# A change to a kernel

A Trainium2 kernel in raw Bass. Each change is traced through the code before it is run; then its result is given, and at the end why.

## The inputs

From the reference program:

~~~python
kernel_name = 'mk_seq_postln_d1_jaxref_r4_386a6e'
_drawn_inputs = setup_inputs
def setup_inputs(seed: int=0):
    np.random.seed(seed)
    _w = jnp.asarray
    def _L0_attn_setup():
        import jax, jax.numpy as jnp
        import numpy as np
        B, N, D = (2, 1024, 512)
        H, DH, W = (8, 128, 128)
        SCALE = 8.0
        def _l2norm(t):
            return t / jnp.maximum(jnp.linalg.norm(t, axis=-1, keepdims=True), 1e-12)
        key = jax.random.key(seed)
        ks = jax.random.split(key, 5)
        return {'x': jax.random.normal(ks[0], (B, N, D), jnp.float32), 'Wq': jax.random.normal(ks[1], (H * DH, D), jnp.float32) * 0.02, 'Wkv': jax.random.normal(ks[2], (2 * H * DH, D), jnp.float32) * 0.02, 'q_scale': jnp.ones((DH,), jnp.float32), 'k_scale': jnp.ones((DH,), jnp.float32), 'Wg': jax.random.normal(ks[3], (H, D), jnp.float32) * 0.02, 'bg': jnp.zeros((H,), jnp.float32), 'Wo': jax.random.normal(ks[4], (D, H * DH), jnp.float32) * 0.02}
    _L0_attn_in = _L0_attn_setup()
    def _L0_ffn_setup():
        import jax, jax.numpy as jnp
        import numpy as np
        B, S, DIM = (2, 512, 512)
        INTER = 256
        E = 8
        K = 2
        N_SHARED = 1
        ROUTE_SCALE = 1.0
        key = jax.random.key(seed)
        ks = jax.random.split(key, 8)
        s_in = 1.0 / np.sqrt(DIM)
        s_hid = 1.0 / np.sqrt(INTER)
        return {'x': jax.random.normal(ks[0], (B, S, DIM), dtype=jnp.float32), 'gate_w': jax.random.normal(ks[1], (E, DIM), dtype=jnp.float32) * s_in, 'w1': jax.random.normal(ks[2], (E, INTER, DIM), dtype=jnp.float32) * s_in, 'w2': jax.random.normal(ks[3], (E, DIM, INTER), dtype=jnp.float32) * s_hid, 'w3': jax.random.normal(ks[4], (E, INTER, DIM), dtype=jnp.float32) * s_in, 'ws1': jax.random.normal(ks[5], (N_SHARED * INTER, DIM), dtype=jnp.float32) * s_in, 'ws2': jax.random.normal(ks[6], (DIM, N_SHARED * INTER), dtype=jnp.float32) * s_hid, 'ws3': jax.random.normal(ks[7], (N_SHARED * INTER, DIM), dtype=jnp.float32) * s_in}
    _L0_ffn_in = _L0_ffn_setup()
    _d = {'L0_attn_x': _L0_attn_in['x'], 'L0_attn_Wq': _L0_attn_in['Wq'], 'L0_attn_Wkv': _L0_attn_in['Wkv'], 'L0_attn_q_scale': _L0_attn_in['q_scale'], 'L0_attn_k_scale': _L0_attn_in['k_scale'], 'L0_attn_Wg': _L0_attn_in['Wg'], 'L0_attn_bg': _L0_attn_in['bg'], 'L0_attn_Wo': _L0_attn_in['Wo'], 'L0_ffn_gate_w': _L0_ffn_in['gate_w'], 'L0_ffn_w1': _L0_ffn_in['w1'], 'L0_ffn_w2': _L0_ffn_in['w2'], 'L0_ffn_w3': _L0_ffn_in['w3'], 'L0_ffn_ws1': _L0_ffn_in['ws1'], 'L0_ffn_ws2': _L0_ffn_in['ws2'], 'L0_ffn_ws3': _L0_ffn_in['ws3']}
    _x0 = _d['L0_attn_x']
    _d['L0_attn_x'] = jax.random.normal(jax.random.fold_in(jax.random.key(seed), 1), (4, 1024, 512), dtype=_x0.dtype)
    del _x0
    return _d
def setup_inputs(seed=0):
    import zlib
    import numpy as np
    out = dict(_drawn_inputs(seed))
    spreads = {'L0_attn_q_scale': (1.0, 0.6), 'L0_attn_k_scale': (1.0, 0.6), 'L0_attn_bg': (0.0, 0.8)}
    factors = {'L0_attn_Wq': 2.705, 'L0_attn_Wg': 5.837}
    for name, (base, spread) in spreads.items():
        noise = np.random.default_rng([zlib.crc32(name.encode()), seed]).standard_normal(out[name].shape)
        drawn = base * np.exp(spread * noise) if base else spread * noise
        out[name] = jnp.asarray(drawn.astype(out[name].dtype))
    for name, factor in factors.items():
        out[name] = (out[name] * factor).astype(out[name].dtype)
    return out
~~~

## The kernel

This version passes the check below. Parts that the changes do not touch are left out, as marked.

~~~python
from contextlib import ExitStack
import concourse.bass as bass
from concourse import mybir
ALU = mybir.AluOpType
ACT = mybir.ActivationFunctionType
F32 = mybir.dt.float32
F32R = mybir.dt.float32r
BF16 = mybir.dt.bfloat16
U32 = mybir.dt.uint32
I32 = mybir.dt.int32
AX_X = mybir.AxisListType.X
P = 128
D = 512
DC = D // P
H = 8
T = 4096
NT = T // P
BLOCKS = 8
E = 8
I = 256
# ... lines 21 to 25 left out
NX = (2 * T + E * (P - 1)) // P
NX += NX % 2
S1 = 12
G = 2
NG = NT // G
SLOTS = E * T + NX * P
NQ = NX + NT
NCOL = 3 * H * P + H + E
DG = D + E
NSC = 2 * NT
RS = 24
def block_kernel(nc, x, xT, wqkvT, woT, wo, wgT, bg, qs, ks, gateT, w13T, w2T, out):
    x2_d = nc.dram_tensor("x2_d", [T, D], F32, kind="Internal").ap()
    slot_d = nc.dram_tensor("slot_d", [SLOTS, 2], F32, kind="Internal").ap()
    eo_d = nc.dram_tensor("eo_d", [2 * T + 4 * P, D], F32, kind="Internal").ap()
    zero_d = nc.dram_tensor("zero_d", [P, D], F32, kind="Internal").ap()
    with ExitStack() as ctx:
# ... lines 43 to 118 left out
        flag = sbuf(sa, "flag", [P, NT // 2])
# ... lines 120 to 135 left out
        zs = sbuf(s3, "zs", [P, NT - S1, D])
# ... lines 137 to 168 left out
        idx_u = sbuf(sb, "idx_u", [P, NX], U32)
        dst_u = sbuf(sb, "dst_u", [P, NX], U32)
# ... lines 171 to 179 left out
        idxc = sbuf(sb, "idxc", [P, E, 1], U32)
        dstc = sbuf(sb, "dstc", [P, E, 1], U32)
# ... lines 182 to 240 left out
        x2_out = [sem(f"x2_out{i}") for i in range(2)]
        rt = sem("rt")
# ... lines 243 to 255 left out
        idx_s = sem("idx_s")
# ... lines 257 to 269 left out
        idxc_s = sem("idxc_s")
        dstc_s = sem("dstc_s")
# ... lines 272 to 282 left out
        eo_out = [sem(f"eo_out{i}") for i in range(4)]
# ... lines 284 to 299 left out
        PROJ = ["q0", "k0", "q1", "k1", "v0", "v1", "v2"]
        QKV_COLS = {"q0": 0, "k0": H * P, "q1": GRP, "k1": H * P + GRP, "v0": 2 * H * P, "v1": 2 * H * P + GRP,
                    "v2": 2 * H * P + GRP + GRP // 2}
        QKV_WIDTH = {"v1": GRP // 2, "v2": GRP // 2 + H + E}
        PROJ_QK = ["q0", "k0", "q1", "k1"]
        W_LOADS = ["q0", "k0", "q1", "k1", "v0", "v1"]
# ... lines 306 to 308 left out
        FIRST_BANK = {"q0": bank[0], "k0": bank[1], "q1": bank[2], "k1": bank[3], "v0": bank[4], "v1": bank[5], "v2": psY}
# ... lines 310 to 317 left out
        def settled(eng):
            eng.sem_inc(turns[eng.engine], 1)
        def stages(s, middle):
            return (middle or s < NT), (middle or 1 <= s <= NT), (middle or s >= 2)
        def kind(q):
            return None if q < 0 or q >= NQ else "ex" if S1 <= q < S1 + NX else "sh"
        def row(q, q0):
            return q - S1 if kind(q0) == "ex" else q if q0 < S1 else q - NX
        def interior(q):
            return S1 + 4 <= q < S1 + NX - 4
        def taken(q, q0):
            return (res_s2 if kind(q0) == "sh" else wres_s), row(q, q0) + 1
        def stored(q, q0):
            return (eo_out if kind(q0) == "sh" else exo_out)[q0 % 4], 4 * (row(q, q0) - q0 % 4) + 16
        def result(q0):
            return eo[:, q0 % 4, :] if q0 % 4 < 2 else eo_b[:, q0 % 4 - 2, :]
        def place(q0):
            return (q0 + 2) % 4 if kind(q0) == "ex" else row(q0, q0) % 5
        def rows_of(q0):
            b = place(q0)
            return bx[:, b, :] if b < 4 else bx2[:, b - 4, :]
        def landed(q, q0):
            if kind(q0) == "ex":
                return bxg_in[place(q0)], 4 * (row(q, q0) - q0 % 4) + 16
            return bx_in[place(q0)], 16 * (row(q, q0) // 5 + 1)
        def place_free(q, q0):
            if kind(q0) == "ex" and q0 >= S1 + 4:
                return tx_s, q - 3
            before = max(p for p in range(q0) if place(p) == place(q0))
            return tx_s, before + 1
        def tile_steps(eng, step):
            for q in range(3, S1 + 8):
                step(q, q)
            with eng.Fori((S1 + 8) // 4, (S1 + NX - 4) // 4) as i:
                for k in range(4):
                    step(4 * i + k, S1 + 8 + k)
            for q in range(S1 + NX - 4, NQ + 1):
                step(q, q)
        PAIRS = NT // 2
        FIRST = S1 + NX
        SLOT_Q = S1 - 3
# ... lines 359 to 361 left out
        EARLY = S1 // 2
# ... lines 363 to 365 left out
        assert all(c < EARLY or at >= 2 * c + 2 - S1 for c, at in zip(ORDER, AT))
# ... lines 367 to 369 left out
        def z_of(n):
            c = ORDER[n]
            return ga[:, n % 4, :, :] if c < EARLY else zs[:, 2 * c - S1:2 * c - S1 + 2, :]
# ... lines 373 to 375 left out
        def _(sp):
# ... lines 377 to 385 left out
            def load(q, q0):
                sp.dma_start(rows_of(q0), x2_d[row(q, q0) * P:(row(q, q0) + 1) * P, :]).then_inc(bx_in[place(q0)], 16)
            def store_rows(w, par):
                sp.wait_ge(x2_s, w + 1)
                settled(sp)
                for dst in (x2_d, eo_d):
                    sp.dma_start(dst[bass.ds(w * P, P), :], xr[:, par, 0:D]).then_inc(x2_out[par], 16)
                sp.dma_start(eo_d[bass.ds(w * P + T, P), :], zero_d).then_inc(zero_out, 16)
            def step(s, j, middle=False, group=None):
                par = j % 2
                proj_on, attn_on, out_on = stages(s, middle)
                if middle or s + 1 < NT:
                    if middle or s >= 1:
                        sp.wait_ge(x_lo, s)
                        settled(sp)
                    sp.dma_start(xt[:, 1 - par, :, :],
                                 xT[:, bass.ds((s + 1) * P, P)].rearrange("(c p) n -> p c n", p=P))\
                      .then_inc(xt_in[1 - par], 16)
                if not middle and s == 2:
                    sp.wait_ge(zero_in, 16)
                    for k in range(4):
                        sp.dma_start(eo_d[2 * T + k * P:2 * T + (k + 1) * P, :], zero_d).then_inc(zero_out, 16)
                if out_on:
                    store_rows(s - 2, par)
                if middle or s >= 2:
                    sp.wait_ge(x2_out[par], 32 * (s // 2) if not middle else 16 * (s - par))
                    settled(sp)
                sp.dma_start(xr[:, par, 0:D], x[bass.ds(s * P, P), :]).then_inc(xr_in[par], 16)
# ... lines 414 to 426 left out
            sp.wait_ge(proj, 7 * NT)
            sp.wait_ge(x_lo, NT + 1)
            sp.wait_ge(ss_s, 4 * NT)
# ... lines 430 to 432 left out
            sp.wait_ge(sim_s, 4 * NT)
            sp.dma_start(sh2_raw[:, :, :], w2T[E, :, :].rearrange("(c p) n -> p c n", p=P)).then_inc(sh2_in, 16)
            load(3, 3)
            store_rows(NT - 2, 0)
# ... lines 437 to 439 left out
            store_rows(NT - 1, 1)
            sp.wait_ge(wo_s, 2 * NT)
            load(4, 4)
            def load_second(q, q0):
                b = q0 % 2
                if q0 >= S1 + 2:
                    sp.wait_ge(w2_lo, row(q, q0) - 1)
                    settled(sp)
                e = nc.values_load(expert_of[0:1, bass.ds(row(q, q0), 1)], engines=[mybir.EngineType.SP], min_val=0,
                                   max_val=E - 1, skip_runtime_bounds_check_because="it is a count cut off at E - 1")
                sp.dma_start(w2_raw[:, b, :, :],
                             w2T[bass.ds(e, 1), :, :].rearrange("a (c p) n -> p (a c) n", p=P)).then_inc(w2_in[b], 16)
            def load_pair(n):
# ... lines 453 to 455 left out
                for dst, src in ((ga, eo_d), (gb, eo_d[T:2 * T, :])):
# ... lines 457 to 469 left out
            def step(q, q0):
                par = q0 % 2
                if q0 + 1 == S1:
                    sp.wait_ge(experts_s, 1)
                if kind(q0 + 1) == "ex":
                    load_second(q + 1, q0 + 1)
                for k in ((5, 6) if q0 == 3 else (q0 + 3,)):
                    if kind(k) == "sh":
                        sp.wait_ge(*place_free(k, k))
# ... lines 479 to 492 left out
            for q in o_out:
                sp.wait_ge(q, 16 * NT // 2)
        @block.gpsimd
        def _(pool):
            def split_x(s, par, first=False):
# ... lines 498 to 500 left out
                settled(pool)
# ... lines 502 to 522 left out
            for i in range(0, NT // 2, BLOCKS // 2):
                pool.memset(flag[:, i:i + 1], BIG).then_inc(consts, 1)
            pool.wait_ge(w_lo, 2)
            pool.memset(kTh[:, 1, :, :].bitcast(F32), 0.0)
            pool.memset(kTl[:, 1, :, :].bitcast(F32), 0.0).then_inc(kv_clear, 1)
            def group_constants():
                pool.iota(rec[:, :, :, 0], pattern=[[P, G], [T, 2]], base=0, channel_multiplier=1,
                          allow_small_or_imprecise_dtypes=True).then_inc(rec_id, 1)
                pool.iota(rec_last[:, :, :, 0], pattern=[[P, G], [T, 2]], base=T - G * P, channel_multiplier=1,
                          allow_small_or_imprecise_dtypes=True).then_inc(route_const, 1)
                pool.memset(tri[:, :], 1.0).then_inc(route_const, 1)
                pool.memset(ones[:, :], 1.0).then_inc(route_const, 1)
                pool.iota(rev[:, :], pattern=[[-1, E]], base=E, channel_multiplier=0,
                          allow_small_or_imprecise_dtypes=True).then_inc(route_const, 1)
                pool.iota(e_base[:, :], pattern=[[T, E]], base=0, channel_multiplier=0,
                          allow_small_or_imprecise_dtypes=True).then_inc(route_const, 1)
                pool.iota(carry[:, :], pattern=[[T, E]], base=0, channel_multiplier=0,
                          allow_small_or_imprecise_dtypes=True).then_inc(route_const, 1)
                pool.wait_ge(route_const, 6)
                pool.affine_select(out=tri[:, :], in_=tri[:, :], compare_op=ALU.is_ge, fill=0.0, base=-1,
                                   pattern=[[1, P]], channel_multiplier=-1).then_inc(route_const, 1)
            def table_constants():
                pool.wait_ge(wo_s, 2 * NT)
                pool.iota(jx[:, :, :], pattern=[[1, NX], [0, E]], base=0, channel_multiplier=0,
                          allow_small_or_imprecise_dtypes=True).then_inc(b_const, 1)
                pool.memset(ones_e[:, :], 1.0).then_inc(b_const, 1)
                pool.iota(jp[:, :], pattern=[[0, E]], base=0, channel_multiplier=1,
                          allow_small_or_imprecise_dtypes=True).then_inc(b_const, 1)
                pool.iota(jp128[:, :], pattern=[[0, NX // 4], [P, 4]], base=0, channel_multiplier=1,
                          allow_small_or_imprecise_dtypes=True).then_inc(b_const, 1)
            def slots_at(g):
                return routed(g, RS - 2 if isinstance(g, int) and g == NG - 1 else RS)
            def scatter_records(g, tiles):
                last = isinstance(g, int) and g == NG - 1
                slots, records = (slot_last, rec_last) if last else (slot_u, rec)
                pool.wait_ge(rt, slots_at(g))
                if not last:
                    pool.wait_ge(rec_id, g + 1)
                settled(pool)
                for t in tiles:
                    for k in range(2):
                        pool.indirect_dma_start(out=slot_d,
                                                out_offset=bass.IndirectOffsetOnAxis(slots[:, k, t:t + 1], 0),
                                                in_=records[:, t, k, :], in_offset=None).then_inc(scat, 16)
            def next_ids(g):
                pool.wait_ge(scat, 32 * G * (g + 1))
                settled(pool)
                pool.tensor_scalar(rec[:, :, :, 0], rec[:, :, :, 0], float(G * P), None, ALU.add).then_inc(rec_id, 1)
            def power(n, first=False):
                pool.wait_ge(ssmax_s, n + 1)
                if not first:
                    pool.wait_ge(scaled, n)
                pool.tensor_tensor(rnorm[:, :], ssmax[:, :], nhalf[:, :], ALU.pow).then_inc(rn_s, 1)
            def normalise(u, g):
                pool.wait_ge(gs_s, 2 * u + g + 1)
                pool.wait_ge(exp_s, 2 * u + g + 1)
                pool.tensor_tensor(pp[:, g * HPG:(g + 1) * HPG, :], pp[:, g * HPG:(g + 1) * HPG, :],
                                   gs[:, g * HPG:(g + 1) * HPG].unsqueeze(2).to_broadcast([P, HPG, 2 * P]),
                                   ALU.mult).then_inc(pn_s, 1)
            def row_power(w):
                pool.wait_ge(ve_s, w + 1)
                pool.tensor_tensor(rstd[:, :], vareps[:, :], nhalf[:, 0:1], ALU.pow).then_inc(rstd_s, 1)
            def step(s, j, middle=False, group=None):
                par = j % 2
                proj_on, attn_on, out_on = stages(s, middle)
                power(4 * s, first=(not middle and s == 0))
                if out_on:
                    row_power(s - 2)
                power(4 * s + 1)
                if attn_on:
                    normalise(s - 1, 0)
                power(4 * s + 2)
                if attn_on:
                    normalise(s - 1, 1)
                power(4 * s + 3)
                if middle or s + 1 < NT:
                    split_x(s + 1, 1 - par, first=(not middle and s == 0))
                if not middle and s == 1:
                    group_constants()
                if j == 0 and middle:
                    next_ids(group - 1)
                if j == 1 and group is not None:
# ... lines 605 to 610 stand in the diff
            normalise(NT - 1, 0)
            row_power(NT - 2)
            normalise(NT - 1, 1)
            next_ids(NG - 3)
# ... lines 615 to 621 stand in the diff
                pool.indirect_dma_start(out=slot_t[0:NX, :], out_offset=None, in_=slot_d.rearrange("(r c) a -> r (c a)", c=P),
# ... lines 623 to 640 stand in the diff
                settled(pool)
                if q0 == S1:
                    pool.wait_ge(zero_out, 16 * (NT + 4))
                    for i in eo_out:
# ... lines 645 to 656 stand in the diff
                pool.tensor_tensor(r, r, nhalf[:, 0:1], ALU.pow).then_inc(frs, 1)
            def add_pair(n):
                b = n % 4
                pool.wait_ge(g_in[b], 32 * (n // 4) + 32)
                pool.tensor_tensor(ga[:, b, :, :], ga[:, b, :, :], gb[:, b, :, :], ALU.add).then_inc(gab_s, 1)
            def pair_power(n):
                b = n % 2
                pool.wait_ge(fmv, 2 * n + 2)
                if n >= 2:
                    pool.wait_ge(o_s, 2 * n - 2)
                pool.tensor_scalar(rs2[:, b, :], mv2[:, b, :, 1], EPS, None, ALU.add).then_inc(fve, 1)
                pool.tensor_scalar(nm2[:, b, :], mv2[:, b, :, 0], -1.0, None, ALU.mult).then_inc(fve, 1)
                pool.wait_ge(fve, 2 * n + 2)
                pool.tensor_tensor(rs2[:, b, :], rs2[:, b, :], nhalf[:, 0:2], ALU.pow).then_inc(frs, 1)
# ... lines 671 to 685 stand in the diff
                    scatter_results(q - 1, q0 - 1)
                if q0 == FIRST + 2:
                    add_pair(0)
                if pair_at(q0) is not None:
                    n = pair_at(q0)
                    if n + 1 < PAIRS:
                        add_pair(n + 1)
                    if n < LAST:
                        pair_power(n)
                if q0 >= NQ - 1:
                    tile_power(q0 - NQ + 1)
            tile_steps(pool, step)
        @block.scalar
        def _(act):
            act.dma_start(wgs[:, 0, :, :], wgT.rearrange("(c p) n -> p c n", p=P)).then_inc(wg_in, 16)
            act.dma_start(wgs[:, 1, :, :], gateT.rearrange("(c p) n -> p c n", p=P)).then_inc(wg_in, 16)
            act.dma_start(bgb[:, :], bg.partition_broadcast(P)).then_inc(small_in, 16)
            act.dma_start(qks[:, :], qs.rearrange("(p a) -> p a", a=1)).then_inc(small_in, 16)
            act.dma_start(ksc[:, :], ks.rearrange("(p a) -> p a", a=1)).then_inc(small_in, 16)
            def weight_high(n):
                if n < 6:
                    act.wait_ge(w_in[n], 16)
                    c0 = QKV_COLS[W_LOADS[n]]
                    act.activation(wh[:, :, c0:c0 + GRP], stage[n], ACT.Copy).then_inc(w_hi, 1)
                else:
                    c = slice((n - 6) * HPG, (n - 5) * HPG)
                    act.wait_ge(wo_in[n - 6], 16)
                    act.activation(woh[:, c, 0:D], wo_raw[:, c, 0:D], ACT.Copy).then_inc(w_hi, 1)
            weight_high(0)
            act.wait_ge(wg_in, 32)
            act.activation(wh[:, :, 3 * H * P:3 * H * P + H], wgs[:, 0, :, :], ACT.Copy)
            weight_high(1)
            weight_high(2)
            def weight_hi(e, chunks=slice(0, DC)):
                act.wait_ge(w13_in[e], 16)
                act.activation(w13h[:, e, chunks, :], w13_f[e][:, chunks, :], ACT.Copy).then_inc(f_hi, 1)
            def split_b(q, q0):
                par = q0 % 2
                act.wait_ge(tx_s, q + 1)
                if q0 >= 2:
                    act.wait_ge(h_s, q - 1)
                act.activation(bh[:, par, :, :], bank[par][:, :], ACT.Copy).then_inc(bx_hi, 1)
            def squares(s, j, n, first=False):
                act.wait_ge(proj, projected(s, PROJ_QK[j]))
                if not first:
                    act.wait_ge(ss_s, n)
                b = FIRST_BANK[PROJ_QK[j]] if isinstance(s, int) and s == 0 else psA[j % 2]
                act.activation(sq[:, :], b[:, :], ACT.Square).then_inc(sq_s, 1)
            def heads_T(u, g, par, middle):
                act.wait_ge(tr_s, 4 * u + 2 * g + 1)
                if middle or u >= 1:
                    act.wait_ge(sim_s, 4 * (u - 1) + 2 * g + 2)
                if not middle and u == 1 and g == 0:
                    act.wait_ge(zero_in, 16)
                act.activation(qTh[:, g * HPG:(g + 1) * HPG, :], psT[0][:, :], ACT.Copy, scale=qks[:, 0:1])\
                   .then_inc(qk_hi, 1)
                act.wait_ge(tr_s, 4 * u + 2 * g + 2)
                if not middle and u == 0 and g == 0:
                    act.wait_ge(w_lo, 2)
                act.activation(kTh[:, par, g * HPG:(g + 1) * HPG, :], psT[1][:, :], ACT.Copy).then_inc(qk_hi, 1)
            def exps(u, g):
                act.wait_ge(masked, 8 * u + 4 * g + 4)
                for h in range(g * HPG, (g + 1) * HPG):
                    ins = act.activation(pp[:, h, :], pp[:, h, :], ACT.Exp, bias=neg_mx[:, h:h + 1], scale=-1.0,
                                         accum_out=esum[:, h:h + 1])
                ins.then_inc(exp_s, 1)
            def p_T(u, g, first):
                for b in range(2):
                    act.wait_ge(pt_s, 4 * u + 2 * g + b + 1)
                    if b == 0 and not first:
                        act.wait_ge(pv_s, 2 * u + g)
                    act.activation(pT[:, 2 * b:2 * b + 2, :], psT[b][:, :], ACT.Copy).then_inc(ptev, 1)
            def o_high(u, g, first):
                act.wait_ge(pv_s, 2 * u + g + 1)
                if not first:
                    act.wait_ge(wo_s, 2 * u)
                act.activation(oh[:, g * HPG:(g + 1) * HPG, :], psO[:, :], ACT.Copy).then_inc(o_hi, 1)
            def v_copy(s, g, par, wait):
                act.wait_ge(proj, projected(s, f"v{g}"))
                if wait:
# ... lines 766 to 845 left out
            def second_hi(q, q0):
                par = q0 % 2
                act.wait_ge(w2_in[par], 8 * (row(q, q0) - par) + 16)
                if q0 >= S1 + 2:
                    act.wait_ge(eo_s, q - 1)
                act.activation(w2h[:, par, :, :], w2_raw[:, par, :, :], ACT.Copy).then_inc(w2_hi, 1)
            def take_shared(q, q0):
                act.wait_ge(eo_s, q + 1)
                if 4 <= q0 < S1:
                    act.wait_ge(*stored(q - 4, q0 - 4))
                dst = result(q0) if q0 < S1 else zs[:, q0 - FIRST, :]
# ... lines 857 to 860 left out
            u = NT - 1
# ... lines 862 to 864 left out
            act.wait_ge(proj, 7 * NT)
            act.wait_ge(x_lo, NT + 1)
# ... lines 867 to 898 left out
            def step(q, q0):
# ... lines 900 to 903 left out
                if kind(q0) == "ex":
# ... lines 905 to 909 left out
                if kind(q0 - 1) == "ex":
                    act.wait_ge(eo_s, q)
                    act.wait_ge(*stored(q - 5, q0 - 5))
                    act.activation(result(q0 - 1), bank[6 + 1 - par][:, :], ACT.Copy,
                                   scale=slot_w[:, bass.ds(row(q - 1, q0 - 1), 1)]).then_inc(wres_s, 1)
                if kind(q0 - 1) == "sh" and q0 - 1 < NQ - 2:
# ... lines 916 to 922 left out
        def _(pe):
# ... lines 924 to 931 left out
            def expert_at(j):
                settled(pe)
                return nc.values_load(expert_of[0:1, bass.ds(j, 1)], engines=[mybir.EngineType.PE], min_val=0,
                                      max_val=E - 1, skip_runtime_bounds_check_because="it is a count cut off at E - 1")
            def hidden(q, q0, e=None, chunks=range(DC)):
# ... lines 937 to 942 left out
                if q0 == S1:
                    pe.wait_ge(f_lo, E)
                if kind(q0) == "ex":
                    hi, lo = (w[:, bass.ds(e, 1), :, :].rearrange("p a c n -> p (a c) n") for w in (w13h, w13l))
# ... lines 947 to 962 left out
            def expert_out(q, q0):
                par = q0 % 2
                pe.wait_ge(gt_lo, q + 1)
                if q0 >= 2:
                    pe.wait_ge(*taken(q - 2, q0 - 2))
                if q0 == 0:
                    pe.wait_ge(sh2_lo, 1)
                if kind(q0) == "ex":
                    pe.wait_ge(w2_lo, row(q, q0) + 1)
# ... lines 972 to 989 left out
            def project(s, name, par, first, s_out=False, group=None):
# ... lines 991 to 998 left out
                if name == "k0":
# ... lines 1000 to 1111 left out
            def step(s, j, middle=False, group=None):
# ... lines 1113 to 1133 left out
                project(s, "k0", par, first, s_out=out_on, group=counted)
# ... lines 1135 to 1151 left out
            u = NT - 1
# ... lines 1153 to 1161 left out
            pe.wait_ge(masked, 8 * NT - 2)
            hidden(0, 0)
            turn_p(u, 0)
            pe.wait_ge(masked, 8 * NT)
# ... lines 1166 to 1173 left out
            pe.wait_ge(ptev, 4 * NT)
            turn_g(0, 0)
            pe.wait_ge(rt, routed(NG - 2, 17))
            pe.wait_ge(res_s, 2 * NT - 1)
# ... lines 1178 to 1180 left out
            pe.wait_ge(o_lo, 2 * NT)
            expert_out(0, 0)
            pe.wait_ge(res_s, 2 * NT)
            expert_out(1, 1)
            def step(q, q0):
# ... lines 1186 to 1194 left out
                if q0 == S1:
                    pe.wait_ge(experts_s, 1)
                e = expert_at(row(q, q0)) if kind(q0) == "ex" else None
# ... lines 1198 to 1206 left out
        def _(dve):
# ... lines 1208 to 1218 left out
            dve.scalar_tensor_tensor(out=wgs[:, 1, :, :], in0=psO[:, 0:E].unsqueeze(1).to_broadcast([P, DC, E]),
                                     scalar=-1.0 / D, in1=wgs[:, 1, :, :], op0=ALU.mult, op1=ALU.add)\
# ... lines 1221 to 1238 left out
            def sums(s, j, first=False):
# ... lines 1240 to 1243 left out
                dve.tensor_reduce(ssum[:, :], sq[:, :].rearrange("p (h d) -> p h d", d=P), AX_X, ALU.add)\
# ... lines 1245 to 1272 left out
            def mask_max(u, g, upar, first, banks=range(2)):
                for b in banks:
# ... lines 1275 to 1278 left out
                    settled(dve)
                    for hh in range(2):
                        h = g * HPG + 2 * b + hh
                        dve.tensor_tensor_reduce(
                            pp[:, h, :], psS[b][:, hh * 2 * P:(hh + 1) * 2 * P],
                            mask[:, 1 - upar:3 - upar, :].rearrange("p k j -> p (k j)"), 1.0, 3e38, ALU.add, ALU.min,
                            neg_mx[:, h:h + 1]).then_inc(masked, 1)
            def gate_scale(u, g, first):
# ... lines 1287 to 1290 left out
                dve.scalar_tensor_tensor(out=gden[:, c], in0=ez[:, c], scalar=1.0, in1=esum[:, c],
                                         op0=ALU.add, op1=ALU.mult).then_inc(gden_s, 1)
# ... lines 1293 to 1301 left out
            def add_gate(s, par, first=False, early=False):
# ... lines 1303 to 1305 left out
                dve.tensor_tensor(zb[:, :], psY[:, GRP // 2:GRP // 2 + H], bgb[:, :], ALU.add)
# ... lines 1307 to 1329 left out
            def layernorm_stats(src, n, bn, m, v, prev):
                dve.bn_stats(bn6[:, :], src).then_inc(bn, 1)
                dve.wait_ge(bn, n + 1)
                settled(dve)
# ... lines 1334 to 1337 left out
                dve.tensor_scalar(vareps[:, :], mv[:, 1:2], EPS, None, ALU.add).then_inc(v, 1)
            def add_rows(w, par, half):
                if half == 0:
# ... lines 1341 to 1343 left out
                    dve.tensor_tensor(xr[:, par, D // 2:DG], psA[1][:, 0:DG - D // 2], xr[:, par, D // 2:DG], ALU.add)\
                       .then_inc(res_s, 1)
                else:
                    dve.wait_ge(wo_s, 2 * w + 2)
                    dve.tensor_tensor(xr[:, par, 0:D // 2], psY[:, 0:D // 2], xr[:, par, 0:D // 2], ALU.add)\
# ... lines 1349 to 1370 left out
            def route_choose(g, first=False, last=False):
# ... lines 1372 to 1377 left out
                chained(dve.tensor_reduce(r_m[:, :], scores_e[:, :, :], AX_X, ALU.add), g, 1)
                chained(dve.reciprocal(r_m[:, :], r_m[:, :]), g, 2)
                chained(dve.tensor_tensor(scores_e[:, :, :], scores_e[:, :, :], per_tile(r_m[:, :]), ALU.mult), g, 3)
                for k, (src, chosen) in enumerate(((scores_e, first_e), (left, second_e))):
# ... lines 1382 to 1388 left out
                    if k == 0:
                        chained(dve.scalar_tensor_tensor(out=left[:, :, :], in0=chosen[:, :, :], scalar=-2.0,
                                                         in1=scores_e[:, :, :], op0=ALU.mult, op1=ALU.add), g, 9)
                chained(dve.tensor_tensor(both_e[:, :, :], first_e[:, :, :], second_e[:, :, :], ALU.add), g, 15)
            def route_rank(g, count, n):
                dve.wait_ge(counts, n)
                chained(dve.tensor_tensor(rank[:, :, :], count[:, 0:G * E].rearrange("p (t e) -> p t e", e=E),
                                          per_expert(carry[:, :]), ALU.add), g, 16)
                chained(dve.tensor_tensor(carry[:, :], count[:, G * E:G * E + E], carry[:, :], ALU.add), g, 17)
            def route_slots(g, n=20, dst=slot_u):
                for k, chosen in enumerate((first_e, second_e)):
                    chained(dve.tensor_tensor(work[:, :, :], rank[:, :, :], chosen[:, :, :], ALU.mult), g, n + 2 * k)
                    chained(dve.tensor_reduce(slot_w4[:, k, :], work[:, :, :], AX_X, ALU.add), g, n + 1 + 2 * k)
# ... lines 1402 to 1459 left out
            def set_mask(s, i, first=False):
                if not first:
                    dve.wait_ge(masked, 8 * (s - 1))
                dve.tensor_scalar(mask[:, 2, :], mask[:, 0, :], flag[:, bass.ds(i, 1)], None, ALU.add)\
# ... lines 1464 to 1470 left out
            def turned_low(q, q0):
                par = q0 % 2
                dve.wait_ge(gt_s, q + 1)
                if q0 == 0:
                    dve.wait_ge(x2_out[0], 32 * NT // 2)
                if q0 >= 2:
                    dve.wait_ge(eo_s, q - 1)
                dve.tensor_tensor(gTl[:, par, :, :].rearrange("p c n -> p (c n)"), bank[4 + par][:, 0:I],
                                  gTh[:, par, :, :].rearrange("p c n -> p (c n)").bitcast(F32), ALU.subtract)\
                   .then_inc(gt_lo, 1)
            def second_low(q, q0):
                par = q0 % 2
                dve.wait_ge(w2_hi, row(q, q0) + 1)
                dve.tensor_tensor(w2l[:, par, :, :], w2_raw[:, par, :, :], w2h[:, par, :, :].bitcast(F32), ALU.subtract)\
                   .then_inc(w2_lo, 1)
            u = NT - 1
            heads_low(u, 0, u % 2, False)
            add_rows(u - 1, 0, 0)
            heads_low(u, 1, u % 2, False)
            add_rows(u - 1, 0, 1)
            mask_max(u, 0, u % 2, False)
            split_b(0, 0)
            mask_max(u, 1, u % 2, False)
            gate_scale(u, 0, False)
            split_b(1, 1)
            row_stats(u - 1, 0, False)
            gate_scale(u, 1, False)
            finish_rows(u - 1, 0, 0)
            route_choose(NG - 2)
            o_low(u, 0)
            o_low(u, 1)
            gate_hidden(0, 0)
            gate_hidden(1, 1)
            split_b(2, 2)
            dve.wait_ge(sh2_hi, 1)
            dve.tensor_tensor(sh2l[:, :, :], sh2_raw[:, :, :], sh2h[:, :, :].bitcast(F32), ALU.subtract).then_inc(sh2_lo, 1)
            add_rows(u, 1, 0)
            route_rank(NG - 2, psA[1][:, DG - D // 2:], NG - 1)
            add_rows(u, 1, 1)
            row_stats(u, 1, False)
            turned_low(0, 0)
            turned_low(1, 1)
            finish_rows(u, 1, 1)
            route_shift(NG - 1, 18)
            split_b(3, 3)
            route_slots(NG - 2)
            gate_hidden(2, 2)
            route_choose(NG - 1, last=True)
            tail = [2 + RS * NG - 2]
            def then(ins):
                tail[0] += 1
                ins.then_inc(rt, 1)
                dve.wait_ge(rt, tail[0])
            def place_blocks():
                dve.wait_ge(b_const, 4)
                then(dve.tensor_tensor(small[:, 0, :], carry[:, :], e_base[:, :], ALU.subtract))
                then(dve.tensor_scalar(small_i[:, 0, :], small[:, 0, :], float(P - 1), None, ALU.add))
                then(dve.tensor_scalar(small_i[:, 1, :], small_i[:, 0, :], 7, None, ALU.arith_shift_right))
                then(dve.tensor_copy(small[:, 1, :], small_i[:, 1, :]))
                then(dve.tensor_tensor_scan(small[:, 2, :], ones_e[:, :], small[:, 1, :], 0.0, ALU.mult, ALU.add))
                then(dve.tensor_scalar(small[:, 3, :], small[:, 1, :], -1.0, float(T // P), ALU.mult, ALU.add))
                then(dve.tensor_scalar(small[:, 4, :], small[:, 2, :], jp[:, 0:1], None, ALU.is_le))
                then(dve.tensor_tensor(small[:, 5, :], small[:, 4, :], small[:, 3, :], ALU.mult))
                then(dve.tensor_reduce(blk_f[:, 0:1], small[:, 5, :], AX_X, ALU.add))
                then(dve.tensor_tensor(blk_f[:, 1:2], blk_f[:, 0:1], jp[:, 0:1], ALU.add))
                dve.tensor_copy(blk_u[:, 0:1], blk_f[:, 1:2]).then_inc(blk_s, 1)
            def place_experts():
                then(dve.tensor_tensor(jx[:, :, :], jx[:, :, :], small[:, 2, :].unsqueeze(1).to_broadcast([P, NX, E]),
                                       ALU.is_ge))
                then(dve.tensor_reduce(slot_f[:, 0, :], jx[:, :, :], AX_X, ALU.add))
                dve.tensor_scalar(expert_of[:, :], slot_f[:, 0, :], float(E - 1), None, ALU.min).then_inc(experts_s, 1)
            def slot_contents():
                b = bank[4 + SLOT_Q % 2]
                dve.wait_ge(experts_s, 1)
                dve.wait_ge(tok_turned, 2)
                then(dve.tensor_copy(slot_f[:, 0, :], b[:, I:I + NX]))
                then(dve.tensor_copy(slot_w[:, :], b[:, I + NX:I + 2 * NX]))
                then(dve.scalar_tensor_tensor(out=slot_f[:, 1, :], in0=slot_f[:, 0, :], scalar=float(2 * T),
                                              in1=jp128[:, :], op0=ALU.is_ge, op1=ALU.mult))
                then(dve.tensor_tensor(slot_f[:, 1, :], slot_f[:, 0, :], slot_f[:, 1, :], ALU.add))
                then(dve.tensor_copy(dst_u[:, :], slot_f[:, 1, :]))
# ... lines 1552 to 1557 stand in the diff
                dve.wait_ge(gab_s, n + 1)
                if ORDER[n] >= EARLY:
                    dve.wait_ge(res_s2, 2 * ORDER[n] + 2)
                    dve.tensor_tensor(z, z, ga[:, n % 4, :, :], ALU.add).then_inc(y_s, 1)
                    dve.wait_ge(y_s, lates(n))
                if n >= 2:
                    dve.wait_ge(fnm, n - 1)
                for k in range(2):
                    m = 2 * n + k
                    if m > 0:
                        dve.wait_ge(fmv, m)
                    dve.bn_stats(bn6[:, :], z[:, k, :]).then_inc(fbn, 1)
                    dve.wait_ge(fbn, m + 1)
                    dve.bn_aggr(mv2[:, b, k, :], bn6[:, :]).then_inc(fmv, 1)
            def finish_tile(k):
                z, b = z_of(LAST)[:, k, :], LAST % 2
                dve.wait_ge(gab_s, LAST + 1)
                dve.wait_ge(eo_s, NQ - 1 + k)
                dve.tensor_tensor(z, bank[6 + (NQ + k) % 2][:, :], ga[:, LAST % 4, k, :], ALU.add).then_inc(y_s, 1)
                dve.wait_ge(y_s, lates(LAST) + k)
                if k == 0:
                    dve.wait_ge(fnm, LAST)
                m = 2 * LAST + k
                dve.wait_ge(fmv, m)
                dve.bn_stats(bn6[:, :], z).then_inc(fbn, 1)
                dve.wait_ge(fbn, m + 1)
                dve.bn_aggr(mv2[:, b, k, :], bn6[:, :]).then_inc(fmv, 1)
                dve.wait_ge(fmv, m + 1)
                dve.tensor_scalar(rs2[:, b, k:k + 1], mv2[:, b, k, 1:2], EPS, None, ALU.add).then_inc(fve, 1)
                dve.wait_ge(frs, LAST + 1 + k)
                if k == 0:
                    dve.wait_ge(o_out[b], 32 * (LAST // 2))
                dve.tensor_scalar(oo[:, b, k, :], z, mv2[:, b, k, 0:1], rs2[:, b, k:k + 1], ALU.subtract, ALU.mult)\
                   .then_inc(last_s, 1)
            def combine(n):
                if n < LAST:
                    total(n)
            def step(q, q0):
                if q0 == SLOT_Q:
                    slot_contents()
                if q0 + 1 < NQ:
                    split_b(q + 1, q0 + 1)
                turned_low(q - 1, q0 - 1)
                if 0 <= q0 - LOW_AT < E:
                    weight_lo(q0 - LOW_AT, 0)
                if q0 == 3:
                    route_rank(NG - 1, bank[4 + q0 % 2][:, I:], NG)
                    route_slots(NG - 1, 18, slot_last)
                if q0 < NQ:
                    gate_hidden(q, q0)
                if q0 == 4:
                    place_blocks()
                if q0 == 5:
# ... lines 1611 to 1618 stand in the diff
                    finish_tile(q0 - NQ + 1)
            tile_steps(dve, step)
            for n in AFTER:
                combine(n)
_INS = ["x", "xT", "wqkvT", "woT", "wo", "wgT", "bg", "qs", "ks", "gateT", "w13T", "w2T"]
def kernel(**inputs):
    import numpy as _np
    import concourse.bacc as _bacc
    from concourse import mybir as _mybir
    from concourse.bass_utils import run_bass_kernel_spmd as _run
    a = {k: _np.asarray(v) for k, v in inputs.items()}
    x = a["L0_attn_x"].reshape(T, D)
    w13 = _np.concatenate([_np.concatenate([a["L0_ffn_w1"], a["L0_ffn_w3"]], axis=1),
                           _np.concatenate([a["L0_ffn_ws1"], a["L0_ffn_ws3"]], axis=0)[None]], axis=0)
    w2 = _np.concatenate([a["L0_ffn_w2"], a["L0_ffn_ws2"][None]], axis=0)
    laid = {
        "x": x,
        "xT": _np.pad(x.T, ((0, 0), (0, P))),
        "wqkvT": _np.concatenate([a["L0_attn_Wq"], a["L0_attn_Wkv"]], axis=0).T,
        "woT": a["L0_attn_Wo"].T,
        "wo": a["L0_attn_Wo"],
        "wgT": a["L0_attn_Wg"].T,
        "bg": a["L0_attn_bg"],
        "qs": a["L0_attn_q_scale"],
        "ks": a["L0_attn_k_scale"],
        "gateT": a["L0_ffn_gate_w"].T,
        "w13T": w13.transpose(0, 2, 1),
        "w2T": w2.transpose(0, 2, 1),
    }
    nc = _bacc.Bacc("TRN2", target_bir_lowering=False, num_devices=1, dynamic_dma_scratch_size=4096)
    arrays, args = {}, []
    for name in _INS:
        arr = _np.ascontiguousarray(laid[name])
        arrays[f"in_{name}"] = arr
        args.append(nc.dram_tensor(f"in_{name}", arr.shape, _mybir.dt.from_np(arr.dtype), kind="ExternalInput").ap())
    out = nc.dram_tensor("out_0", (T, D), F32, kind="ExternalOutput").ap()
    block_kernel(nc, *args, out)
    r = _run(nc, [arrays], core_ids=[0])
    return r.results[0]["out_0"].reshape(a["L0_attn_x"].shape)
~~~

## The check

Each version is built for the chip and then run in the instruction-level simulator with its race detector on. The run must end, and the outputs must be finite and agree with the reference within bounds. A version can fail by a data race, a semaphore race, a deadlock, NaN or inf, wrong values, a read of memory that it has not written, or a refusal by the build. The simulator fills memory that was never written with NaN and refuses most reads of bytes that still belong to an earlier tile.

## Change 1, to the kernel above

~~~diff
--- before.py
+++ after.py
@@ -605,6 +605,12 @@
                     if not middle:
                         pool.wait_ge(tok_zero, 16)
                     scatter_records(group, range(G))
+            def z_store(k, k0):
+                if k0 == 0:
+                    for i in x2_out:
+                        pool.wait_ge(i, 32 * NT // 2)
+                pool.wait_ge(*taken(k, k0))
+                pool.dma_start(eo_d[k * P:(k + 1) * P, :], result(k0), accum_op=ALU.add).then_inc(eo_out[k0 % 4], 16)
             in_steps(pool, step)
             pool.wait_ge(f_hi, 1)
             pool.tensor_tensor(sh13l[:, :, :], sh_raw[:, :, :], sh13h[:, :, :].bitcast(F32), ALU.subtract).then_inc(sh_lo, 1)
@@ -615,7 +621,9 @@
             row_power(NT - 1)
             scatter_records(NG - 2, range(G))
             table_constants()
+            z_store(0, 0)
             scatter_records(NG - 1, range(G))
+            z_store(1, 1)
             def slot_table():
                 pool.wait_ge(blk_s, 1)
                 pool.wait_ge(scat, 16 * NSC)
@@ -623,18 +631,11 @@
                                         in_offset=bass.IndirectOffsetOnAxis(blk_u[0:NX, 0:1], 0)).then_inc(tok_in, 16)
             def gather(q, q0):
                 b = place(q0)
-                pool.wait_ge(*place_free(q, q0))
-                settled(pool)
-                pool.tensor_copy(idxc[:, b, :], idx_u[:, bass.ds(row(q, q0), 1)]).then_inc(idxc_s, 1)
                 pool.wait_ge(idxc_s, row(q, q0) + 1)
                 settled(pool)
                 pool.indirect_dma_start(out=bx[:, b, :], out_offset=None, in_=x2_d,
                                         in_offset=bass.IndirectOffsetOnAxis(idxc[:, b, :], 0)).then_inc(bxg_in[b], 16)
             def scatter_results(q, q0):
-                if q0 >= S1 + 4:
-                    pool.wait_ge(*stored(q - 4, q0 - 4))
-                    settled(pool)
-                pool.tensor_copy(dstc[:, q0 % 4, :], dst_u[:, bass.ds(row(q, q0), 1)]).then_inc(dstc_s, 1)
                 pool.wait_ge(*taken(q, q0))
                 settled(pool)
                 pool.wait_ge(dstc_s, row(q, q0) + 1)
@@ -645,12 +646,6 @@
                         pool.wait_ge(i, 16 * S1 // 4)
                 pool.indirect_dma_start(out=eo_d, out_offset=bass.IndirectOffsetOnAxis(dstc[:, q0 % 4, :], 0),
                                         in_=result(q0), in_offset=None, compute_op=ALU.add).then_inc(exo_out[q0 % 4], 16)
-            def z_store(k, k0):
-                if k0 == 0:
-                    for i in x2_out:
-                        pool.wait_ge(i, 32 * NT // 2)
-                pool.wait_ge(*taken(k, k0))
-                pool.dma_start(eo_d[k * P:(k + 1) * P, :], result(k0), accum_op=ALU.add).then_inc(eo_out[k0 % 4], 16)
             def tile_power(k):
                 r = rs2[:, LAST % 2, k:k + 1]
                 pool.wait_ge(fve, 2 * LAST + k + 1)
@@ -671,15 +666,15 @@
                 pool.wait_ge(frs, n + 1)
                 pool.tensor_tensor(nm2[:, b, :], nm2[:, b, :], rs2[:, b, :], ALU.mult).then_inc(fnm, 1)
             def step(q, q0):
-                if kind(q0 + 3) == "ex":
-                    if q0 + 3 == S1:
-                        pool.wait_ge(idx_s, 1)
-                        for i in x2_out:
-                            pool.wait_ge(i, 32 * NT // 2)
+                if kind(q0 + 4) == "ex" and q0 + 4 > S1 + 1:
+                    gather(q + 4, q0 + 4)
+                if q0 >= 4 and q0 - 2 < S1:
+                    z_store(q0 - 2, q0 - 2)
+                if q0 + 3 == S1:
+                    for i in x2_out:
+                        pool.wait_ge(i, 32 * NT // 2)
                     gather(q + 3, q0 + 3)
-                for k in ((0, 1) if q0 == 3 else (q0 - 2,)):
-                    if k < S1:
-                        z_store(k, k)
+                    gather(q + 4, q0 + 4)
                 if q0 == 6:
                     slot_table()
                 if kind(q0 - 1) == "ex":
@@ -1552,6 +1547,15 @@
                 then(dve.tensor_scalar(slot_f[:, 1, :], slot_f[:, 0, :], float(T), float(T), ALU.is_ge, ALU.mult))
                 then(dve.tensor_tensor(slot_f[:, 0, :], slot_f[:, 0, :], slot_f[:, 1, :], ALU.subtract))
                 dve.tensor_scalar(idx_u[:, :], slot_f[:, 0, :], float(T - 1), None, ALU.min).then_inc(idx_s, 1)
+            def gather_index(q, q0):
+                dve.wait_ge(*place_free(q, q0))
+                settled(dve)
+                dve.tensor_copy(idxc[:, place(q0), :], idx_u[:, bass.ds(row(q, q0), 1)]).then_inc(idxc_s, 1)
+            def scatter_index(q, q0):
+                if q0 >= S1 + 4:
+                    dve.wait_ge(*stored(q - 4, q0 - 4))
+                    settled(dve)
+                dve.tensor_copy(dstc[:, q0 % 4, :], dst_u[:, bass.ds(row(q, q0), 1)]).then_inc(dstc_s, 1)
             def total(n):
                 b = n % 2
                 z = z_of(n)
@@ -1611,8 +1615,15 @@
                     place_experts()
                 if 0 <= q0 - LOW_AT < E:
                     weight_lo(q0 - LOW_AT, 1)
+                if kind(q0 + 4) == "ex" and q0 + 4 > S1 + 1:
+                    gather_index(q + 4, q0 + 4)
+                if q0 + 3 == S1:
+                    dve.wait_ge(idx_s, 1)
+                    gather_index(q + 3, q0 + 3)
+                    gather_index(q + 4, q0 + 4)
                 if kind(q0) == "ex":
                     second_low(q, q0)
+                    scatter_index(q, q0)
                 if pair_at(q0) is not None:
                     combine(pair_at(q0))
                 if q0 >= NQ - 1:
~~~

### Trace

1. Hunks in order.
   - Hunk 1: `z_store` is now defined before `in_steps`. It touches eo_d, eo_out, x2_out, res_s2 or wres_s.
   - Hunk 2: `z_store(0, 0)` goes before and `z_store(1, 1)` after `scatter_records(NG - 1, ...)`.
   - Hunk 3: `gather` and `scatter_results` lose the index copies and the waits on tx_s and on the stored scatter.
   - Hunk 4: the old `z_store` place is removed.
   - Hunk 5: the Pool `step` gathers four tiles ahead (was three), and the `idx_s` wait goes. Stores 0 and 1 leave step 3.
   - Hunk 6: `gather_index` and `scatter_index` are new on Vector, touching idxc, dstc, idxc_s, dstc_s, tx_s, exo_out.
   - Hunk 7: the Vector `step` calls them.

2. Constants. NX = (8192 + 1016) // 128 = 71, made 72. NT = 32, S1 = 12, NQ = 104, FIRST = 84, SLOT_Q = 9. `tile_steps` runs 3..19 unrolled, then i = 5..19 with q0 = 20..23 (q = 20..79), then 80..104.

3. Do both engines cover the same gathers in the same order? Both use `kind(q0 + 4) == "ex" and q0 + 4 > S1 + 1`, so tile 14 is first taken at step 10. Step 9 (`q0 + 3 == S1`) adds 12 and 13 on both. At q0 = 11 the tile is 15, at 19 it is 23. In the loop, 20..79 give 24..83. Step 80 sees kind(84) = "sh" and stops. That is 72 tiles, rows 0..71, once each. `idxc_s` is raised only on Vector, and row r waits for r + 1: 1 for tile 12, 72 for tile 83. The largest column is 4*19+3+4-12 = 71, inside idx_u's 72. The counts match.

4. Is the bx place free, now that Pool no longer waits on `place_free`? Vector waits `*place_free(q, q0)` before the copy, and Pool issues the gather only after `pool.wait_ge(idxc_s, row(q, q0) + 1)`, so the order passes through Vector.
   - Tile 12 has place 2, whose last shared tile is 7: tx_s >= 8.
   - Tile 13, place 3, tile 8: tx_s >= 9.
   - Tile 14, place 0, tile 10: tx_s >= 11.
   - Tile 15, place 1, tile 11: tx_s >= 12.
   - Tile 24 at step 20: tx_s >= 21, so tile 20, which held place (22)%4 = 2, is turned; tile 24's place is 26%4 = 2 as well.

   Four places and four tiles of lookahead fit exactly. Vector at step q already runs `split_b(q + 1, ...)`, whose operand tx_s covers q + 1, so the wait adds no new dependency.

5. Can Vector overwrite idxc[:, b] while an older gather still reads its offsets? For tile 24, the older reader is gather 20. tx_s >= 21 says tile 20 was turned by the PE, which needs its rows landed on bxg_in. The PE's own wait line is left out, but `landed` gives 4*(row - q0%4)+16, the full count for that gather. The Trainium skill's DMA page says that the full 16 means that all data landed, hence the offsets were consumed. No overlap.

6. Who writes idx_u and dst_u before Vector reads them? Both come from `slot_contents`, at the start of Vector step 9. dst_u is written by `then(...)`, which waits on rt afterwards. idx_u's write raises `idx_s`, and step 9 does `dve.wait_ge(idx_s, 1)` before the first `gather_index`. The Vector page warns that a same-engine read after write needs a semaphore; that wait supplies it, and later reads follow it.

7. dstc. `scatter_index(q, q0)` runs at Vector steps 12..83, and Pool scatters q at step q + 1 after `dstc_s` >= row + 1: 1 for tile 12, 72 for 83. Columns q0%4 for tiles 12..15 are fresh. Tile 16 waits `stored(12, 12)`: exo_out[0] >= 4*(0-0)+16 = 16, i.e. scatter 12 is complete. Tile 20: row 4, 4*(4-0)... here stored is asked for tile 16, row 4, giving 4*4+16 = 32, the second scatter on that semaphore. Scatter 20 itself cannot have been issued, since it needs Vector's copy, so no later increment can meet the wait.

8. Does the new Vector wait make a cycle? Vector step q waits for scatter q-4, which Pool issues in step q-3. There Pool first waits for idxc_s of tile q+1, made by Vector at step q-3, earlier than step q. The scatter needs wres_s for q-4, from ACT at its step q-3, which waits eo_s >= q-3 and `stored(q - 8)`. The eo result needs gt_lo from `turned_low(q - 4)`, Vector step q-3, and w2_lo from `second_low(q - 4)`, Vector step q-4. Everything points backwards. With q = 16: scatter 12, Pool step 13, Vector steps 12 and 13. In the other direction, Pool step q waits on the end of Vector step q, which passes `gate_hidden(q)`; the PE's `expert_out(q - 1)` waits for taken(q - 3), and ACT there waits for scatter q - 7, Pool step q - 6. No cycle.

9. Start of the chain at step 9. Pool issues store 7, then waits idxc_s >= 1. Vector step 9 needs tok_turned, which follows `slot_table` at Pool step 6, already issued. The PE's expert_out(8) needs taken(6), and `take_shared(6)` waits stored(2), issued at Pool step 4. Progress holds.

10. `z_store(0, 0)` before the last records: can Pool block something it needs? It waits x2_out both >= 512 and res_s2 >= 1. x2_out[1] needs `store_rows(NT - 1, 1)`, which needs finish_rows on Vector and `row_power(NT - 1)`, issued earlier on Pool. res_s2 needs `expert_out(0, 0)`, whose printed waits include routed(NG-2, 17), res_s, o_lo, gt_lo and sh2_lo, which belong to Vector's code before `tile_steps`, and ptev, which belongs to ACT's `p_T`. The last records feed only scat and `slot_table` at step 6. ACT's call for tile 0 stands in left-out lines; nothing printed makes it need those records. Store 1 keeps its old place relative to them.

11. Are all stores issued once? 0 and 1 are early, then `q0 >= 4 and q0 - 2 < S1` gives 2..11 at steps 4..13. At step 13 store 11 precedes scatter 12, whose guard asks each eo_out for 16*12//4 = 48: three stores per semaphore. It is met. x2_out is also awaited at step 9 before the first gather of x2_d, so those rows are stored.

12. Operand legality. The copies are [P, 1] uint32 SBUF to SBUF on Vector. Vector computes in fp32, exact below 2^24, and indices stay below 8704. The dynamic column comes from bass.ds, as Vector already does with `flag`. No PSUM is touched. `z_store` uses only `taken` and `result`, defined earlier, so names resolve.

13. idxc and dstc may overlay earlier buffers; the allocation lines are left out. Vector writes them first at steps 9 and 12, after tok_turned, which follows all records and so the whole attention phase, and after writing idx_u and dst_u from the same stack.

14. Weighing. Nothing found fails. The riskiest new access is Vector's rewrite of idxc[:, b] together with a gather four ahead into the same place; `dve.wait_ge(*place_free(q, q0))` closes it. What remains is the omitted allocation and ACT's prologue. The forecast is a pass.

Verdict before the run: it passes the check (chance of passing: 87 in 100).

### Result

The version passed the check.

## Why change 1 passed

A near version failed with a data race:

~~~text
RaceCondition: Single-core race (core 0)
READ(idx_u) without proper synchronization with prior op WRITE(idx_u) which is DVE instruction #1978, but this READ is only synchronized with DVE instructions through #1977.
Prior Instruction I-8419 : DVE TensorScalarPtr wait:S[rt]>=403 out=[dt.uint32@idx_u_set:[[72, 128], [1, 72]]] in=[dt.float32@slot_f_set:[[144, 128], [1, 72]], 4095] op0=AluOpType.min reverse0=False op1=AluOpType.bypass reverse1=False apply_transpose=False is_tensor_scalar_addr=False is_scalar_tensor_tensor=False is_tensor_tensor_scan=False negate_second_output=False  update:S[idx_s]++1
[cut]
~~~

From that version to this one:

~~~diff
--- before.py
+++ after.py
@@ -667,5 +667,5 @@
                 pool.tensor_tensor(nm2[:, b, :], nm2[:, b, :], rs2[:, b, :], ALU.mult).then_inc(fnm, 1)
             def step(q, q0):
-                if kind(q0 + 4) == "ex" and q0 + 4 > S1:
+                if kind(q0 + 4) == "ex" and q0 + 4 > S1 + 1:
                     gather(q + 4, q0 + 4)
                 if q0 >= 4 and q0 - 2 < S1:
@@ -1616,5 +1616,5 @@
                 if 0 <= q0 - LOW_AT < E:
                     weight_lo(q0 - LOW_AT, 1)
-                if kind(q0 + 4) == "ex" and q0 + 4 > S1:
+                if kind(q0 + 4) == "ex" and q0 + 4 > S1 + 1:
                     gather_index(q + 4, q0 + 4)
                 if q0 + 3 == S1:
~~~

The easiest place to break was Vector's first read of idx_u. `slot_contents` writes idx_u at Vector step 9 and raises idx_s without a `then` wait, and the first reads of idx_u, in `gather_index`, fall in the same step.

In the passing version, at q0 = 9 the test `q0 + 4 > S1 + 1` is 13 > 13, which is false. Both first copies (tiles 12 and 13) are therefore made in the block that begins with `dve.wait_ge(idx_s, 1)`.

The near version tested `q0 + 4 > S1`, 13 > 12, so `gather_index(13)` ran before that wait. Its only wait, `place_free` (tx_s >= 9), and the increment in `settled(dve)` name no idx_s. The message fits: the write is the `min` operation updating idx_s, DVE instruction #1978, and the read is synchronized only through #1977. The reader itself is cut from the message. Among the printed lines only `gather_index` reads idx_u in that version, and its call for tile 13 is the only one that stands before the idx_s wait; the repair changes nothing else than the guard that let this call through and the same guard on Pool.

The deciding rule comes from the message, and the Trainium skill's VectorE page warns of such reads: a Vector instruction that reads what an earlier Vector instruction wrote needs a semaphore wait or an explicit drain between them. Tile 13 would also have been copied twice in the near version; the effect of that on idxc_s was not run.

The trace in hindsight. The forecast was right. Step 6 decided it: it names the idx_s wait as standing before the first `gather_index`. Step 3 supplies the other half, that tile 14 is first taken by the lookahead at step 10 and that step 9 takes 12 and 13.

No step's conclusion proved false. One link in step 8 is misworded: Pool step q does not wait on the end of Vector step q, because `gather_index` stands after `gate_hidden(q)` but before `second_low`, `scatter_index` and `combine`. The argument does not change.

Recounted: NX = 72, tx_s thresholds 8, 9, 11, 12 and 21, exo_out thresholds 16 and 32, and 48 per eo_out all hold.

Steps 4, 5, 10 and 13 rest partly on left-out lines: Vector's `split_b`, the PE's wait on landed rows, ACT's prologue and the other allocations. Step 13 says that the allocation lines are left out, but those of idxc, dstc, idx_u and dst_u are printed, all with `sb`; what is left out is how `sbuf` and `sb` place them against earlier buffers. The pass settles these doubts for the simulator; no chip run is shown.

To carry over. When index copies move to the engine that also computes the indices, and a lookahead is lengthened, evaluate the loop's guard at the first step by hand. Check that no copy is issued ahead of the wait on the producing instruction's semaphore, same engine or not.
